# A change to a kernel

A Trainium2 kernel in raw Bass. Each change is traced through the code before it is run; then its result is given, and at the end why.

## The inputs

The reference program's inputs, by name, type and shape:

~~~text
x: float32 [8, 128, 256]
fside_S2_0: float32 [128]
ctx_2048: float32 [8, 128, 256]
L0_attn_Wq: float32 [256, 256]
L0_attn_bq: float32 [256]
L0_attn_Bq: float32 [16, 256]
L0_attn_Aq: float32 [256, 16]
L0_attn_Wk: float32 [256, 256]
L0_attn_bk: float32 [256]
L0_attn_Bk: float32 [16, 256]
L0_attn_Ak: float32 [256, 16]
L0_attn_Wv: float32 [256, 256]
L0_attn_bv: float32 [256]
L0_attn_Bv: float32 [16, 256]
L0_attn_Av: float32 [256, 16]
L0_attn_Wo: float32 [256, 256]
L0_attn_bo: float32 [256]
L0_attn_Bo: float32 [16, 256]
L0_attn_Ao: float32 [256, 16]
L0_xattn_k: float32 [16, 256]
L0_ffn_wg: float32 [256, 8]
L0_ffn_w1: float32 [8, 128, 256]
L0_ffn_w2: float32 [8, 256, 128]
~~~

## The kernel

This version passes the check below. Parts that the changes do not touch are left out, as marked.

~~~python
from contextlib import ExitStack
import concourse.bass as bass
from concourse import mybir
F32 = mybir.dt.float32
F32R = mybir.dt.float32r
I32 = mybir.dt.int32
ALU = mybir.AluOpType
ACT = mybir.ActivationFunctionType
AX = mybir.AxisListType
B = 8
S = 128
D = 256
C = D // 128
HEADS, HD = 16, 16
GH = 4
TILES = 2
CHUNKS = B * C
RANK = 16
LORA = 8.0 / RANK
SCALE = HD ** -0.5
NH = 16
CH = S // NH
E, TOP, HID = 8, 4, 128
EPS = 1e-5
ROOT_ONE, ROOT_MANY = 3, 4
MATS = 4
Q, K, V, O = range(MATS)
HALVES = 2
HB = B // HALVES
CONV_BUFS = 4
TOEP_SLOTS = CONV_BUFS
XT_BUFS = 4
EXPERT_BUFS = 4
HID_BUFS = 4
ROOT_AT, GUESS_AT = 7, 5
LAST_ROOT_AT, LAST_GUESS_AT = 4, 4
WHOLE = E - 3
WARM, WARM_ON = 6, 3
GROUP = 32
AHEAD = 2
FFN_W = C * E * HID + E * D
W_PARTS = 8
W_PART = FFN_W // W_PARTS
HMASK, IDENT, BLOCK, TRI, CONSTS = 0, 4, 132, 260, 324
def program(nc, x, xT, ctx_rows, ctx_cols, WT, lora_mats, bqk, bvo, skip_bias, toep, ffnT, wgT, consts, out):
    with ExitStack() as stack:
        def sb(name, shape, dt=F32):
            return stack.enter_context(nc.sbuf_tensor(name, shape, dt))
        def sem(name):
            return stack.enter_context(nc.semaphore(name))
# ... lines 51 to 62 left out
        ffn_hi = sb("ffn_hi", [128, FFN_W], F32R)
        ffn_lo = sb("ffn_lo", [128, FFN_W], F32R)
# ... lines 65 to 70 left out
        earlier = const_sb[:, TRI:TRI + E * E]
# ... lines 72 to 88 left out
        x2 = x_sb
        stats = sb("stats", [S, HB, 6])
        moments = sb("moments", [S, HB, 2])
        nw_h = sb("nw_h", [S, HB])
        nw_a = sb("nw_a", [S, HB])
        rstd = sb("rstd", [S, HB])
        logs = sb("logs", [S, HB])
        three_halves = sb("three_halves", [S, HB])
        minus_one = sb("minus_one", [S, HB])
        offset = sb("offset", [S, HB])
        final_offset = sb("final_offset", [S, 2])
        x1_offset = sb("x1_offset", [S, 1])
        vT = sb("vT", [128, B, C, S])
        skip_ctx = sb("skip_ctx", [S, B, D])
        gated = direct = skip_ctx
        z = sb("z", [128, 2, HB * C * CH * CH])
        mixT = vT
        x2T = kM[:].rearrange("p u c w s -> p u (c w s)")
        x2T_hi = sb("x2T_hi", [128, C, B * S], F32R)
        x2T_lo = sb("x2T_lo", [128, C, B * S], F32R)
# ... lines 109 to 119 left out
        hT_hi = sb("hT_hi", [HID, HID_BUFS, 2 * S], F32R)
        hT_lo = sb("hT_lo", [HID, HID_BUFS, 2 * S], F32R)
        final = x1
        bank = [stack.enter_context(nc.psum_tensor(f"bank{i}", [128, 512], F32)) for i in range(8)]
# ... lines 124 to 127 left out
        ps_hidden, ps_expert = bank[3:5], [*bank[0:3], bank[5]]
# ... lines 129 to 150 left out
        var_ready, logged, guessed, newton = sem("var_ready"), sem("logged"), sem("guessed"), sem("newton")
# ... lines 152 to 156 left out
        kv_ready, conv_done, z_ready, mixT_ready = sem("kv_ready"), sem("conv_done"), sem("z_ready"), sem("mixT_ready")
        mix_done, x2_summed, x2_ready = sem("mix_done"), sem("x2_summed"), sem("x2_ready")
        x2T_done, x2T_ready, gate_done, gating, gate_exp = (
            sem("x2T_done"), sem("x2T_ready"), sem("gate_done"),
            sem("gating"), sem("gate_exp"))
        gate_apart = sem("gate_apart")
        w_hi_ready, w_lo_ready, x2T_split, h_split, skip_ready = (
            sem("w_hi_ready"), sem("w_lo_ready"), sem("x2T_split"), sem("h_split"), sem("skip_ready"))
        h_done, h_ready, expert_done, combined = sem("h_done"), sem("h_ready"), sem("expert_done"), sem("combined")
        final_ready, last_ready, final_mean, final_at = sem("final_ready"), sem("last_ready"), sem("final_mean"), sem("final_at")
        def half(n):
            return slice(HB * n, HB * n + HB)
        def w1(t, c, e):
            return t[:, c * E * HID + e * HID:c * E * HID + (e + 1) * HID]
        def w2(t, e):
            return t[:, C * E * HID + e * D:C * E * HID + (e + 1) * D]
        block = stack.enter_context(nc.Block())
        @block.sync
        def _(sp):
            sp.dma_start(kv[0:2 * GROUP, 0], lora_mats[0:2 * GROUP]).then_inc(ld_lora[0], 16)
            sp.dma_start(w_sb[:, Q], WT[:, Q]).then_inc(ld_w[Q], 16)
            sp.dma_start(w_sb[:, K], WT[:, K]).then_inc(ld_w[K], 16)
            sp.dma_start(xT_sb[:, 0], xT[0]).then_inc(ld_xT[0], 16)
            sp.wait_ge(ld_w[K], 16)
            sp.dma_start(w_sb[:, V:], WT[:, V:]).then_inc(ld_w[2], 16)
            sp.dma_start(xT_sb[:, 1], xT[1]).then_inc(ld_xT[1], 16)
            sp.dma_start(const_sb[:, IDENT:], consts[:, IDENT:]).then_inc(ld_const, 16)
            sp.dma_start(bvo_sb[:], bvo.partition_broadcast(128)).then_inc(ld_bvo, 16)
            sp.dma_start(x_sb[:], x.rearrange("b s d -> s b d")).then_inc(ld_x, 16)
            for b in range(2, XT_BUFS):
                sp.dma_start(xT_sb[:, b], xT[b]).then_inc(ld_xT[b], 16)
            sp.dma_start(ctx_r[:], ctx_rows.rearrange("b s d -> s b d")).then_inc(ld_ctx_rows, 16)
            sp.dma_start(ffn_sb[:], ffnT[:, 0:FFN_W // 2]).then_inc(ld_ffn, 16)
            sp.dma_start(ctx_c[:], ctx_cols).then_inc(ld_ctx_cols, 16)
            for b in range(XT_BUFS, B):
                sp.wait_ge(v_done, b - XT_BUFS + 1)
                sp.dma_start(xT_sb[:, b % XT_BUFS], xT[b]).then_inc(ld_xT[b % XT_BUFS], 16)
            for u in range(TOEP_SLOTS):
                sp.dma_start(toep_sb[:, u], toep[u]).then_inc(ld_toep[u], 16)
            sp.dma_start(wg_sb[:], wgT).then_inc(ld_wg, 16)
            sp.wait_ge(w_lo_ready, W_PARTS // 2)
            sp.dma_start(ffn_sb[:], ffnT[:, FFN_W // 2:]).then_inc(ld_ffn, 16)
            for n in range(HALVES):
                with sp.Fori(TOEP_SLOTS if n == 0 else 0, NH - TOEP_SLOTS + 1, TOEP_SLOTS) as i:
                    for u in range(TOEP_SLOTS):
                        sp.wait_ge(conv_done, NH * n + i + u - TOEP_SLOTS + 1)
                        sp.dma_start(toep_sb[:, u], toep[bass.ds(i + u, 1)].rearrange("o p k m -> (o p) k m")
                                     ).then_inc(ld_toep[u], 16)
            for b in range(B - 2):
                sp.wait_ge(final_ready, b + 1)
                sp.dma_start(out[b], final[:, b]).then_inc(stored, 16)
            sp.wait_ge(last_ready, 1)
            sp.dma_start(out[B - 2], final[:, B - 2]).then_inc(stored, 16)
            sp.wait_ge(stored, 16 * B)
        @block.scalar
        def _(act):
# ... lines 213 to 216 left out
            def qk_out(m):
# ... lines 218 to 221 left out
                nc.scalar.activation(qT[:, b % 2, c], ps[:, 2 * at * S:(2 * at + 1) * S], ACT.Identity,
                                     bias=bq_scaled[:, c:c + 1], scale=SCALE).then_inc(qk_ready, 1)
                nc.scalar.activation(kT[:, b % 2, c], ps[:, (2 * at + 1) * S:(2 * at + 2) * S], ACT.Identity,
                                     bias=bqk_sb[:, K, c:c + 1]).then_inc(qk_ready, 1)
            def exp(n, t):
                b, c = n // C, n % C
# ... lines 228 to 240 left out
            def vT_out(b):
                act.wait_ge(vT_done, b + 1)
                nc.scalar.copy(vT[:, b].rearrange("p c s -> p (c s)"), ps_v[:, D:2 * D]).then_inc(vT_ready, 1)
            def log_variance(call, n, at=0):
                act.wait_ge(var_ready, call + 1)
                nc.scalar.activation(logs[:, at:at + n], nw_h[:, at:at + n], ACT.Ln, scale=-2.0).then_inc(logged, 1)
            def guess_root(call, n, at=0):
                act.wait_ge(logged, call + 1)
                nc.scalar.activation(rstd[:, at:at + n], logs[:, at:at + n], ACT.Exp, scale=-0.5).then_inc(guessed, 1)
            def weights_hi(part, second):
                nc.scalar.copy(ffn_hi[:, bass.ds(W_PART * part, W_PART)],
                               ffn_sb[:, bass.ds(W_PART * (part - W_PARTS // 2 * second), W_PART)]).then_inc(w_hi_ready, 1)
            nc.scalar.preload_act_table_set("natural_log_exp_and_others")
            act.wait_ge(warm_ready, 1)
# ... lines 255 to 302 left out
            def x2_norm(n):
                act.wait_ge(offset_ready if n == 0 else offset_here, 1)
                for q in range(HB):
                    nc.scalar.activation(x2[:, HB * n + q], x2[:, HB * n + q], ACT.Identity, bias=offset[:, q:q + 1],
                                         scale=rstd[:, q:q + 1]).then_inc(x2_ready, 1)
            def x2T_out(n):
                for q in range(2):
                    for t in (x2T, x2T_hi):
                        pair = 2 * n + q
                        act.wait_ge(x2T_done, pair + 1)
                        nc.scalar.copy(t[:].rearrange("p c (b s) -> p c b s", b=B)[:, :, 2 * pair:2 * pair + 2, :],
                                       ps_turn[q][:].rearrange("p (b c s) -> p c b s", b=2, c=C)).then_inc(x2T_ready, 1)
            def final_norm(p):
                act.wait_ge(final_at, p + 1)
                for u in range(2):
                    nc.scalar.activation(final[:, 2 * p + u], x2[:, 2 * p + u], ACT.Identity, bias=final_offset[:, u:u + 1],
                                         scale=rstd[:, u:u + 1]).then_inc(final_ready, 1)
            def gate_exponent(n):
                act.wait_ge(gating, GATING_OPS * n + GATE_SHIFTED)
                nc.scalar.activation(soft[:, half(n)], soft[:, half(n)], ACT.Exp).then_inc(gate_exp, 1)
            def relu(k, e, first=False):
                act.wait_ge(h_done, k + 1)
                if not first:
                    act.wait_ge(h_split, k - HID_BUFS + 1)
                    act.wait_ge(expert_done, k - HID_BUFS + 1)
                for t in (hT, hT_hi):
                    nc.scalar.activation(t[:, e % HID_BUFS], ps_hidden[e % 2][:, 0:2 * S], ACT.Relu).then_inc(h_ready, 1)
            x2_norm(0)
            x2T_out(0)
            for e in range(E):
                relu(e, e, e < HID_BUFS)
                if e == 1:
                    gate_exponent(0)
            relu(E, 0)
            log_variance(B + 1, HB)
            guess_root(B + 1, HB)
            relu(E + 1, 1)
            x2_norm(1)
            relu(E + 2, 2)
            relu(E + 3, 3)
            relu(E + 4, 4)
            x2T_out(1)
            log_variance(B + 2, 2)
            guess_root(B + 2, 2)
            for k in range(E + 5, E * B // 2):
                if k > 2 * E and k % E == (GUESS_AT if k < E * (B // 2 - 1) else LAST_GUESS_AT):
                    log_variance(B + 1 + k // E, 2)
                    guess_root(B + 1 + k // E, 2)
                relu(k, k % E)
                if k == 2 * E:
                    gate_exponent(1)
                if k % E == 1 and k > E + 1:
                    final_norm(k // E - 2)
            final_norm(B // 2 - 2)
            log_variance(B + B // 2 + 1, 2, 2)
            guess_root(B + B // 2 + 1, 2, 2)
            act.wait_ge(last_ready, 2)
            act.dma_start(out[B - 1], final[:, B - 1]).then_inc(stored, 16)
        @block.gpsimd
        def _(pool):
            nc.gpsimd.memset(vz[:], 0.0).then_inc(cleared, 1)
            nc.gpsimd.memset(three_halves[:], 1.5).then_inc(cleared, 1)
            nc.gpsimd.memset(minus_one[:], -1.0).then_inc(cleared, 1)
            def mask_keys(m):
                b, c = m // C, m % C
# ... lines 368 to 370 left out
                nc.gpsimd.tensor_tensor(
                    kM[:, b % 2, c], kT[:, b % 2, c].unsqueeze(1).to_broadcast([128, GH, S]),
                    head_mask.unsqueeze(2).to_broadcast([128, GH, S]), ALU.mult).then_inc(kM_ready, 1)
            def inverse_root(call):
                at = ROOT_ONE * call
                hv, a, y = nw_h[:, 0:1], nw_a[:, 0:1], rstd[:, 0:1]
                pool.wait_ge(guessed, call + 1)
                nc.gpsimd.tensor_tensor(a, y, y, ALU.mult).then_inc(newton, 1)
                pool.wait_ge(newton, at + 1)
                nc.gpsimd.tensor_scalar(a, a, hv, 1.5, ALU.mult, ALU.add).then_inc(newton, 1)
                pool.wait_ge(newton, at + 2)
                nc.gpsimd.tensor_tensor(y, y, a, ALU.mult).then_inc(newton, 1)
            def inverse_roots(call, at, n):
                hv, a, y = nw_h[:, 0:n], nw_a[:, 0:n], rstd[:, 0:n]
                pool.wait_ge(guessed, call + 1)
                nc.gpsimd.tensor_tensor(a, y, y, ALU.mult).then_inc(newton, 1)
                pool.wait_ge(newton, at + 1)
                nc.gpsimd.tensor_tensor(a, a, hv, ALU.mult).then_inc(newton, 1)
                pool.wait_ge(newton, at + 2)
                nc.gpsimd.tensor_tensor(a, a, three_halves[:, 0:n], ALU.add).then_inc(newton, 1)
                pool.wait_ge(newton, at + 3)
                nc.gpsimd.tensor_tensor(y, y, a, ALU.mult).then_inc(newton, 1)
            def row_offset():
                pool.wait_ge(newton, ROOT_ONE * B + ROOT_MANY)
                nc.gpsimd.tensor_tensor(offset[:], moments[:, :, 0], rstd[:], ALU.mult).then_inc(offset_mult, 1)
                pool.wait_ge(offset_mult, 1)
                nc.gpsimd.tensor_tensor(offset[:], offset[:], minus_one[:], ALU.mult).then_inc(offset_ready, 1)
            def base(b, slot):
                pool.wait_ge(direct_ready, b + 1)
                nc.gpsimd.tensor_tensor(x1[:, b], x1_now[:, slot], direct[:, b], ALU.add).then_inc(base_ready, 1)
            def products(n, h, slot, first=False):
                k = NH * n + h
                if not first:
# ... lines 404 to 411 left out
            def with_bias(b):
                nc.gpsimd.tensor_tensor(x_sb[:, b], x_sb[:, b], bvo_sb[:, 1], ALU.add).then_inc(xb_ready, 1)
            def skip_rows(b):
                nc.gpsimd.tensor_scalar(skip_ctx[:, b], ctx_r[:, b], skip_sb[:, 0:1], None, ALU.mult).then_inc(skip_ready, 1)
            def gate_direct(b, slot):
                pool.wait_ge(skip_ready, b + 1)
                pool.wait_ge(x1_ready, b + 1)
                nc.gpsimd.tensor_tensor(gated[:, b], x1_now[:, slot], skip_ctx[:, b], ALU.mult).then_inc(gated_ready, 1)
            def weights_lo(part, second):
                pool.wait_ge(w_hi_ready, part + 1)
# ... lines 422 to 460 left out
            def x1_offset_here(b):
                pool.wait_ge(newton, ROOT_ONE * (b + 1))
                nc.gpsimd.tensor_scalar(x1_offset[:], moments[:, 0, 0:1], rstd[:, 0:1], -1.0, ALU.mult, ALU.mult
                                        ).then_inc(x1_offset_ready, 1)
# ... lines 465 to 495 left out
                products(1, NH - CONV_BUFS + u, u)
            weights_lo(W_PARTS - 1, 1)
            def split_x2T(pair):
                pool.wait_ge(x2T_ready, 2 * pair + 2)
                at = lambda t: t[:, :, 2 * S * pair:2 * S * (pair + 1)]
                nc.gpsimd.tensor_tensor(at(x2T_lo), at(x2T), at(x2T_hi).bitcast(F32), ALU.subtract).then_inc(x2T_split, 1)
            def split_hidden(k, e, first=False):
                pool.wait_ge(h_ready, 2 * k + 2)
                if not first:
                    pool.wait_ge(expert_done, k - HID_BUFS + 1)
                u = e % HID_BUFS
                nc.gpsimd.tensor_tensor(hT_lo[:, u], hT[:, u], hT_hi[:, u].bitcast(F32), ALU.subtract).then_inc(h_split, 1)
            def gates_apart(n):
                every_pair = [S, HB, E, E]
                theirs = gate[:, half(n)].unsqueeze(2).to_broadcast(every_pair)
                own = gate[:, half(n)].unsqueeze(3).to_broadcast(every_pair)
                pool.wait_ge(gating, GATING_OPS * n + 1)
                nc.gpsimd.tensor_tensor(apart[:, half(n)].rearrange("p b (e f) -> p b e f", e=E), theirs, own, ALU.subtract
                                        ).then_inc(gate_apart, 1)
            def final_offsets(p):
                pool.wait_ge(newton, ROOT_ONE * B + ROOT_MANY * (p + 2))
                if p > 0:
                    pool.wait_ge(final_ready, 2 * p)
                nc.gpsimd.tensor_tensor(final_offset[:], moments[:, 0:2, 0], rstd[:, 0:2], ALU.mult).then_inc(final_mean, 1)
                pool.wait_ge(final_mean, p + 1)
                nc.gpsimd.tensor_tensor(final_offset[:], final_offset[:], minus_one[:, 0:2], ALU.mult).then_inc(final_at, 1)
            split_x2T(0)
            split_x2T(1)
            gates_apart(0)
            for e in range(E):
                split_hidden(e, e, e < HID_BUFS)
            split_hidden(E, 0)
            split_hidden(E + 1, 1)
            split_hidden(E + 2, 2)
            split_hidden(E + 3, 3)
            split_hidden(E + 4, 4)
            split_x2T(2)
            split_hidden(E + 5, 5)
            split_x2T(3)
            for k in range(E + 6, E * B // 2):
                split_hidden(k, k % E)
                if k == E + 7:
                    gates_apart(1)
                p = k // E
                if k % E == (ROOT_AT if p < B // 2 - 1 else LAST_ROOT_AT):
                    inverse_roots(B + 1 + p, ROOT_ONE * B + ROOT_MANY * p, 2)
                    final_offsets(p - 1)
        @block.vector
        def _(dve):
            def row(t, b):
                return t[:, bass.ds(b, 1), :].rearrange("p o d -> p (o d)")
            def statistics(rows, at=0):
                n = len(rows)
                dve.drain()
                for u, r in enumerate(rows):
                    nc.vector.bn_stats(stats[:, at + u], r)
                variances(n, at)
            def variances(n, at=0):
                cols = slice(at, at + n)
                dve.drain()
                for u in range(n):
                    nc.vector.bn_aggr(moments[:, at + u], stats[:, at + u])
                dve.drain()
                nc.vector.tensor_scalar(nw_h[:, cols], moments[:, cols, 1], EPS, -0.5, ALU.add, ALU.mult
                                        ).then_inc(var_ready, 1)
            def root_here(call, n, at=0):
                done = 3 * (call > B + 1)
                hv, a, y = nw_h[:, at:at + n], nw_a[:, at:at + n], rstd[:, at:at + n]
                dve.wait_ge(guessed, call + 1)
                nc.vector.tensor_tensor(a, y, y, ALU.mult).then_inc(rooted, 1)
                dve.wait_ge(rooted, done + 1)
                nc.vector.tensor_tensor(a, a, hv, ALU.mult).then_inc(rooted, 1)
                dve.wait_ge(rooted, done + 2)
                nc.vector.scalar_tensor_tensor(out=y, in0=a, scalar=1.5, in1=y, op0=ALU.add, op1=ALU.mult).then_inc(rooted, 1)
                dve.wait_ge(rooted, done + 3)
            def layernorm(rows, outs, ready, at=0):
                for u, (r, o) in enumerate(zip(rows, outs)):
                    nc.vector.tensor_scalar(o, r, moments[:, at + u, 0:1], rstd[:, at + u:at + u + 1], ALU.subtract,
                                            ALU.mult).then_inc(ready, 1)
            def x1_norm(b):
                dve.wait_ge(newton, ROOT_ONE * (b + 1))
                if b >= 2:
                    dve.wait_ge(base_ready, b - 1)
                layernorm([x1[:, b]], [x1_now[:, b % 2]], x1_ready)
# ... lines 580 to 592 left out
            def row_bound(n, t):
# ... lines 594 to 597 left out
                nc.vector.tensor_reduce(bound[:, c, t], ps_heads[c][t][:].rearrange("p (h k) -> p h k", h=GH), AX.X,
                                        ALU.max, negate=True).then_inc(bound_ready, 1)
            def inverse(b):
                dve.wait_ge(probs_ready, 2 * C * (b + 1))
# ... lines 602 to 611 left out
            def inv_out(b):
                dve.wait_ge(inv_turned, b + 1)
                nc.vector.tensor_copy(invT[:], ps_attn[:, D:2 * D]).then_inc(invT_ready, 1)
# ... lines 615 to 751 left out
            def issue(ins):
                ins.then_inc(gating, 1)
            def settled(n, count):
                dve.wait_ge(gating, GATING_OPS * n + count)
            def gate_order(n):
                h = half(n)
                dve.wait_ge(gate_done, n + 1)
                parts = ps_gates[n][:, 0:HB * 2 * E].rearrange("p (b t e) -> p b t e", b=HB, t=2)
                issue(nc.vector.tensor_reduce(gate[:, h], parts.rearrange("p b t e -> p b e t"), AX.X, ALU.add))
                settled(n, 1)
                issue(nc.vector.tensor_reduce(top[:, h], gate[:, h], AX.X, ALU.max))
                settled(n, 2)
                issue(nc.vector.tensor_tensor(soft[:, h], gate[:, h], top[:, h].unsqueeze(2).to_broadcast(full),
                                              ALU.subtract))
            def gate_rank(n):
                h = half(n)
                dve.wait_ge(gate_apart, n + 1)
                issue(nc.vector.scalar_tensor_tensor(out=ties[:, h], in0=apart[:, h], scalar=0.0,
                                                     in1=earlier.unsqueeze(1).to_broadcast([S, HB, E * E]),
                                                     op0=ALU.is_equal, op1=ALU.mult))
                settled(n, 4)
                issue(nc.vector.scalar_tensor_tensor(out=above[:, h], in0=apart[:, h], scalar=0.0, in1=ties[:, h],
                                                     op0=ALU.is_gt, op1=ALU.add))
                settled(n, 5)
                issue(nc.vector.tensor_reduce(rank[:, h], above[:, h].rearrange("p b (e f) -> p b e f", e=E), AX.X, ALU.add))
            def gate_soft(n):
                h = half(n)
                settled(n, 6)
                issue(nc.vector.tensor_scalar(chosen[:, h], rank[:, h], float(TOP), None, ALU.is_lt))
                dve.wait_ge(gate_exp, n + 1)
                issue(nc.vector.scalar_tensor_tensor(out=soft[:, h], in0=rank[:, h], scalar=float(TOP), in1=soft[:, h],
                                                     op0=ALU.is_lt, op1=ALU.mult))
                settled(n, 8)
                issue(nc.vector.tensor_reduce(total[:, h], soft[:, h], AX.X, ALU.add))
                settled(n, 9)
                issue(nc.vector.reciprocal(total[:, h], total[:, h]))
            def gate_weight(n):
                h = half(n)
                settled(n, 10)
                issue(nc.vector.tensor_tensor(soft[:, h], soft[:, h], total[:, h].unsqueeze(2).to_broadcast(full), ALU.mult))
                settled(n, 11)
                issue(nc.vector.scalar_tensor_tensor(out=weight[:, h], in0=soft[:, h], scalar=1.0, in1=soft[:, h],
                                                     op0=ALU.add, op1=ALU.subtract))
                settled(n, 12)
                issue(nc.vector.tensor_tensor(weight[:, h], weight[:, h], chosen[:, h], ALU.mult))
                settled(n, 13)
            def combine(p, e, first=False):
                k = E * p + e
                dve.wait_ge(expert_done, k + 1)
                for u in range(2):
                    if not first:
                        dve.wait_ge(combined, 2 * k + u - 1)
                    nc.vector.scalar_tensor_tensor(
                        out=row(x2, 2 * p + u), in0=ps_expert[e % EXPERT_BUFS][:, u * D:(u + 1) * D],
                        scalar=row(weight, 2 * p + u)[:, e:e + 1], in1=row(x2, 2 * p + u),
                        op0=ALU.mult, op1=ALU.add).then_inc(combined, 1)
            gate_order(0)
            x2_sum(2)
            x2_sum(3)
            gate_rank(0)
            gate_soft(0)
            nc.vector.bn_stats(stats[:, 0], x2[:, HB])
            gate_weight(0)
            nc.vector.bn_stats(stats[:, 1], x2[:, HB + 1])
            for e in range(E):
                combine(0, e, e == 0)
                if e < 2:
                    nc.vector.bn_stats(stats[:, e + 2], x2[:, HB + e + 2])
                if e == 2:
                    variances(HB)
                if e == 4:
                    root_here(B + 1, HB)
                    nc.vector.scalar_tensor_tensor(out=offset[:], in0=moments[:, :, 0], scalar=-1.0, in1=rstd[:],
                                                   op0=ALU.mult, op1=ALU.mult).then_inc(offset_here, 1)
            dve.wait_ge(x2_ready, B)
            statistics([x2[:, 0], x2[:, 1]])
            for e in range(6):
                combine(1, e)
            gate_order(1)
            combine(1, 6)
            gate_rank(1)
            combine(1, 7)
            gate_soft(1)
            gate_weight(1)
            for p in range(2, B // 2):
                for e in range(E if p < B // 2 - 1 else WHOLE):
                    combine(p, e)
                    if e == 0:
                        dve.wait_ge(final_at, p - 1)
                        statistics([x2[:, 2 * p - 2], x2[:, 2 * p - 1]])
            def combine_batch(e, u):
                k = E * (B // 2 - 1) + e
                b = B - 2 + u
                dve.wait_ge(expert_done, k + 1 + e - WHOLE + u)
                dve.wait_ge(combined, 2 * k - 1 + u)
                nc.vector.scalar_tensor_tensor(
                    out=x2[:, b], in0=ps_by_batch[e - WHOLE][u][:, 0:D], scalar=weight[:, b, e:e + 1], in1=x2[:, b],
                    op0=ALU.mult, op1=ALU.add).then_inc(combined, 1)
            def batch_stats(u):
                dve.wait_ge(combined, E * B - 1 + u)
                nc.vector.bn_stats(stats[:, 2 + u], x2[:, B - 2 + u])
            for e in range(WHOLE, E - 1):
                combine_batch(e, 0)
                combine_batch(e, 1)
            combine_batch(E - 1, 0)
            batch_stats(0)
            combine_batch(E - 1, 1)
            batch_stats(1)
            variances(2, at=2)
            root_here(B + B // 2 + 1, 2, at=2)
            layernorm([x2[:, B - 2], x2[:, B - 1]], [final[:, B - 2], final[:, B - 1]], last_ready, 2)
        @block.tensor
        def _(pe):
            mm = nc.tensor.matmul
            turn_block = nc.tensor.transpose
            pe.wait_ge(warm_ready, 1)
            def warming(count):
                for _ in range(count):
                    mm(bank[0][:, 0:S], warm[:], warm[:], start=True, stop=True)
            def lora():
                for ready in ld_lora:
                    pe.wait_ge(ready, 16)
                for c in range(C):
                    for m in range(MATS):
                        last = mm(ps_lora[m][:, c * D:(c + 1) * D], lora_sb[m][:, c * 128:(c + 1) * 128],
                                  lora_sb[m][:, D:2 * D], start=True, stop=True)
                last.then_inc(lora_done, 1)
            def project_qk(m):
                b, c = m // C, m % C
# ... lines 881 to 887 left out
                for mat in (Q, K):
                    if m == 0:
                        pe.wait_ge(w_ready, mat + 1)
                    for d in range(C):
                        last = mm(ps[:, (2 * at + mat) * S:(2 * at + mat + 1) * S], w_sb[:, mat, d, c * 128:(c + 1) * 128],
                                  xT_sb[:, b % XT_BUFS, d], start=(d == 0), stop=(d == C - 1))
                last.then_inc(qk_done, 1)
            def project_v(b):
                if b > 0:
# ... lines 897 to 899 left out
                for d in range(C):
                    last = mm(ps_v[:, 0:D], xT_sb[:, b % XT_BUFS, d], w_sb[:, V, d], start=(d == 0), stop=(d == C - 1))
                last.then_inc(v_done, 1)
            def scores(n):
                b, c = n // C, n % C
# ... lines 905 to 912 left out
                for t in range(TILES):
                    rows = slice(64 * t, 64 * t + 64)
                    mm(ps_heads[c][t][:], qT[rows, b % 2, c], kM[rows, b % 2, c].rearrange("p w s -> p (w s)"), start=True,
                       stop=True).then_inc(scores_done, 1)
            def turn(n, t):
                c = n % C
                pe.wait_ge(probs_ready, 2 * n + t + 1)
                for r in range(GH):
                    last = turn_block(ps_heads[c][t][:, r * S:(r + 1) * S], probs[:, c, t, r * S:(r + 1) * S], ident)
                last.then_inc(turned_done, 1)
            def weigh(n):
                b, c = n // C, n % C
# ... lines 925 to 1038 left out
            def turn_mix(pair):
                for b in (2 * pair, 2 * pair + 1):
                    for c in range(C):
                        at = (b % 2) * D + c * 128
                        last = turn_block(ps_turn[b // 2 % 2][:, at:at + 128], mixT[:, b, c], ident)
                last.then_inc(mix_done, 1)
            def turn_x2(n):
                for b in range(HB * n, HB * n + HB):
                    pe.wait_ge(x2_ready, b + 1)
                    for c in range(C):
                        at = (b % 2) * D + c * 128
                        last = turn_block(ps_turn[b // 2 % 2][:, at:at + 128], x2[:, b, c * 128:(c + 1) * 128], ident)
                    if b % 2:
                        last.then_inc(x2T_done, 1)
            def gate_rows(n, first, count):
                pe.wait_ge(wg_lo_ready, 1)
                pe.wait_ge(x2T_split, 2 * n + (first + count) // 2)
                for q in range(first, first + count):
                    tokens = slice((HB * n + q) * S, (HB * n + q + 1) * S)
                    at = 2 * E * q
                    whole = lambda c, start, stop: mm(ps_gates[n][:, at:at + 2 * E], x2T_hi[:, c, tokens],
                                                      wg_parts[:, c].rearrange("p t e -> p (t e)"), start=start, stop=stop)
                    whole(0, True, False)
                    for c in range(C):
                        mm(ps_gates[n][:, at:at + E], x2T_lo[:, c, tokens], wg_parts[:, c, 0], start=False, stop=False)
                    last = whole(1, False, True)
                if first + count == HB:
                    last.then_inc(gate_done, 1)
            for u in range(CONV_BUFS):
                convolve(NH + u, u)
# ... lines 1069 to 1076 left out
            for u in range(CONV_BUFS):
                convolve(2 * NH - CONV_BUFS + u, u)
                if u == 1:
                    turn_x2(0)
            def passes(out, hi, lo, rhs_hi, rhs_lo, start, stop):
                mm(out, lo, rhs_hi, start=start, stop=False)
                mm(out, hi, rhs_lo, start=False, stop=False)
                return mm(out, hi, rhs_hi, start=False, stop=stop)
            def hidden(p, e, first=False):
                k = E * p + e
                if e == 0:
                    pe.wait_ge(x2T_split, p + 1)
                if not first:
                    pe.wait_ge(h_ready, 2 * k - 2)
                for c in range(C):
                    at = lambda t: t[:, c, bass.ds(2 * S * p, 2 * S)]
                    last = passes(ps_hidden[e % 2][:, 0:2 * S], w1(ffn_hi, c, e), w1(ffn_lo, c, e), at(x2T_hi), at(x2T_lo),
                                  c == 0, c == C - 1)
                last.then_inc(h_done, 1)
            def expert(p, e, first=False):
                k = E * p + e
                pe.wait_ge(h_split, k + 1)
                if not first:
                    pe.wait_ge(combined, 2 * (k - EXPERT_BUFS) + 2)
                for u in range(2):
                    at = lambda t: t[:, e % HID_BUFS, u * S:(u + 1) * S]
                    last = passes(ps_expert[e % EXPERT_BUFS][:, u * D:(u + 1) * D], at(hT_hi), at(hT_lo), w2(ffn_hi, e),
                                  w2(ffn_lo, e), True, True)
                last.then_inc(expert_done, 1)
            pe.wait_ge(w_lo_ready, W_PARTS)
            hidden(0, 0, True)
            hidden(0, 1, True)
            pe.wait_ge(z_ready, 2 * NH - CONV_BUFS + 1)
            gate_rows(0, 0, HB)
            pe.wait_ge(mixT_ready, 2 * NH)
            pe.wait_ge(x2T_ready, 4)
            turn_mix(B // 4)
            turn_mix(B // 4 + 1)
            pe.wait_ge(z_ready, 2 * NH)
            def hidden_and_expert(p, e, first=False, last=False):
                if not last or e + AHEAD < E:
                    hidden(p + (e + AHEAD) // E, (e + AHEAD) % E)
                expert(p + e // E, e % E, first)
            for e in range(E + 2):
                if e == 3:
                    pe.wait_ge(gating, 1)
                hidden_and_expert(0, e, e < EXPERT_BUFS)
            for e in range(2, E + 2):
                hidden(1 + (e + AHEAD) // E, (e + AHEAD) % E)
                if e == 6:
                    gate_rows(1, 2, 2)
                expert(1 + e // E, e % E)
                if e == 2:
                    turn_x2(1)
                if e == 5:
                    gate_rows(1, 0, 2)
            for e in range(2, E + 2):
                hidden_and_expert(2, e)
            for e in range(2, WHOLE):
                hidden_and_expert(B // 2 - 1, e, last=True)
            def expert_by_batch(e):
                k = E * (B // 2 - 1) + e
                pe.wait_ge(h_split, k + 1)
                pe.wait_ge(combined, 2 * (k - EXPERT_BUFS) + 2)
                for u in range(2):
                    rows = lambda t: t[:, e % HID_BUFS, u * S:(u + 1) * S]
                    passes(ps_by_batch[e - WHOLE][u][:, 0:D], rows(hT_hi), rows(hT_lo), w2(ffn_hi, e), w2(ffn_lo, e), True,
                           True).then_inc(expert_done, 1)
            pe.wait_ge(x2T_ready, 8)
            pe.wait_ge(gating, GATING_OPS + 1)
            hidden(B // 2 - 1, E - 1)
            pe.wait_ge(h_ready, E * B - 2)
            for e in range(WHOLE, E):
                expert_by_batch(e)
CLEARED = 3
GATE_SHIFTED = 3
GATING_OPS = 13
INS = ["x", "xT", "ctx_rows", "ctx_cols", "WT", "lora_mats", "bqk", "bvo", "skip_bias", "toep", "ffnT", "wgT",
       "consts"]
def kernel(**inputs):
# ... lines 1157 to 1197 left out
    args = [nc.dram_tensor(f"in_{n}", arrays[f"in_{n}"].shape, mybir.dt.from_np(arrays[f"in_{n}"].dtype),
                           kind="ExternalInput").ap() for n in INS]
    out = nc.dram_tensor("out", (B, S, D), F32, kind="ExternalOutput").ap()
# ... lines 1201 to 1204 left out
~~~

## The check

Each version is built for the chip and then run in the instruction-level simulator with its race detector on. The run must end, and the outputs must be finite and agree with the reference within bounds. A version can fail by a data race, a semaphore race, a deadlock, NaN or inf, wrong values, a read of memory that it has not written, or a refusal by the build. The simulator fills memory that was never written with NaN and refuses most reads of bytes that still belong to an earlier tile.

## Change 1, to the kernel above

~~~diff
--- before.py
+++ after.py
@@ -32,12 +32,15 @@
 XT_BUFS = 4
 EXPERT_BUFS = 4
 HID_BUFS = 4
-ROOT_AT, GUESS_AT = 7, 5
+ROOT_AT, GUESS_AT = 7, 6
 LAST_ROOT_AT, LAST_GUESS_AT = 4, 4
 WHOLE = E - 3
 WARM, WARM_ON = 6, 3
 GROUP = 32
 AHEAD = 2
+UNITS = E * B // 2
+PAIRED = UNITS // HALVES
+NARROW = 2
 FFN_W = C * E * HID + E * D
 W_PARTS = 8
 W_PART = FFN_W // W_PARTS
@@ -96,7 +99,7 @@
         three_halves = sb("three_halves", [S, HB])
         minus_one = sb("minus_one", [S, HB])
         offset = sb("offset", [S, HB])
-        final_offset = sb("final_offset", [S, 2])
+        final_offset = sb("final_offset", [S, HB])
         x1_offset = sb("x1_offset", [S, 1])
         vT = sb("vT", [128, B, C, S])
         skip_ctx = sb("skip_ctx", [S, B, D])
@@ -170,6 +173,16 @@
             return t[:, c * E * HID + e * HID:c * E * HID + (e + 1) * HID]
         def w2(t, e):
             return t[:, C * E * HID + e * D:C * E * HID + (e + 1) * D]
+        def unit(k):
+            return (k % 2, k // 2) if k < PAIRED else (k // E, k % E)
+        def hidden_part(k):
+            p, e = unit(k)
+            at = 2 * S * p if k < PAIRED else 0
+            return ps_hidden[e % 2][:, at:at + 2 * S]
+        def hidden_count(k):
+            if k < 2 * NARROW:
+                return 1 + k // 2 + NARROW * (k % 2)
+            return NARROW + 1 + k // 2 if k < PAIRED else NARROW + PAIRED // 2 + 1 + k - PAIRED
         block = stack.enter_context(nc.Block())
         @block.sync
         def _(sp):
@@ -312,50 +325,55 @@
                         act.wait_ge(x2T_done, pair + 1)
                         nc.scalar.copy(t[:].rearrange("p c (b s) -> p c b s", b=B)[:, :, 2 * pair:2 * pair + 2, :],
                                        ps_turn[q][:].rearrange("p (b c s) -> p c b s", b=2, c=C)).then_inc(x2T_ready, 1)
-            def final_norm(p):
-                act.wait_ge(final_at, p + 1)
-                for u in range(2):
-                    nc.scalar.activation(final[:, 2 * p + u], x2[:, 2 * p + u], ACT.Identity, bias=final_offset[:, u:u + 1],
-                                         scale=rstd[:, u:u + 1]).then_inc(final_ready, 1)
+            def final_norm(call, first, count, at=0):
+                act.wait_ge(final_at, call + 1)
+                for u in range(count):
+                    nc.scalar.activation(final[:, first + u], x2[:, first + u], ACT.Identity,
+                                         bias=final_offset[:, at + u:at + u + 1], scale=rstd[:, at + u:at + u + 1]
+                                         ).then_inc(final_ready, 1)
             def gate_exponent(n):
                 act.wait_ge(gating, GATING_OPS * n + GATE_SHIFTED)
                 nc.scalar.activation(soft[:, half(n)], soft[:, half(n)], ACT.Exp).then_inc(gate_exp, 1)
-            def relu(k, e, first=False):
-                act.wait_ge(h_done, k + 1)
-                if not first:
+            def relu(k):
+                act.wait_ge(h_done, hidden_count(k))
+                if k >= HID_BUFS:
                     act.wait_ge(h_split, k - HID_BUFS + 1)
                     act.wait_ge(expert_done, k - HID_BUFS + 1)
                 for t in (hT, hT_hi):
-                    nc.scalar.activation(t[:, e % HID_BUFS], ps_hidden[e % 2][:, 0:2 * S], ACT.Relu).then_inc(h_ready, 1)
+                    nc.scalar.activation(t[:, k % HID_BUFS], hidden_part(k), ACT.Relu).then_inc(h_ready, 1)
             x2_norm(0)
             x2T_out(0)
-            for e in range(E):
-                relu(e, e, e < HID_BUFS)
-                if e == 1:
-                    gate_exponent(0)
-            relu(E, 0)
+            relu(0)
+            relu(2)
+            gate_exponent(0)
+            relu(1)
+            relu(3)
+            for k in range(4, E + 1):
+                relu(k)
             log_variance(B + 1, HB)
             guess_root(B + 1, HB)
-            relu(E + 1, 1)
+            relu(E + 1)
             x2_norm(1)
-            relu(E + 2, 2)
-            relu(E + 3, 3)
-            relu(E + 4, 4)
+            for k in range(E + 2, E + 6):
+                relu(k)
             x2T_out(1)
-            log_variance(B + 2, 2)
-            guess_root(B + 2, 2)
-            for k in range(E + 5, E * B // 2):
-                if k > 2 * E and k % E == (GUESS_AT if k < E * (B // 2 - 1) else LAST_GUESS_AT):
-                    log_variance(B + 1 + k // E, 2)
-                    guess_root(B + 1 + k // E, 2)
-                relu(k, k % E)
-                if k == 2 * E:
+            for k in range(E + 6, UNITS):
+                if k == PAIRED + GUESS_AT:
+                    log_variance(B + 2, HB)
+                    guess_root(B + 2, HB)
+                if k == PAIRED + E + LAST_GUESS_AT:
+                    log_variance(B + 3, 2)
+                    guess_root(B + 3, 2)
+                relu(k)
+                if k == PAIRED:
                     gate_exponent(1)
-                if k % E == 1 and k > E + 1:
-                    final_norm(k // E - 2)
-            final_norm(B // 2 - 2)
-            log_variance(B + B // 2 + 1, 2, 2)
-            guess_root(B + B // 2 + 1, 2, 2)
+                if k == PAIRED + E + 1:
+                    final_norm(0, 0, 2)
+                if k == PAIRED + E + 2:
+                    final_norm(0, 2, 2, 2)
+            final_norm(1, HB, 2)
+            log_variance(B + 4, 2, 2)
+            guess_root(B + 4, 2, 2)
             act.wait_ge(last_ready, 2)
             act.dma_start(out[B - 1], final[:, B - 1]).then_inc(stored, 16)
         @block.gpsimd
@@ -499,11 +517,11 @@
                 pool.wait_ge(x2T_ready, 2 * pair + 2)
                 at = lambda t: t[:, :, 2 * S * pair:2 * S * (pair + 1)]
                 nc.gpsimd.tensor_tensor(at(x2T_lo), at(x2T), at(x2T_hi).bitcast(F32), ALU.subtract).then_inc(x2T_split, 1)
-            def split_hidden(k, e, first=False):
-                pool.wait_ge(h_ready, 2 * k + 2)
-                if not first:
+            def split_hidden(k):
+                pool.wait_ge(h_ready, 2 * (2 * NARROW if 0 < k < 2 * NARROW - 1 else k + 1))
+                if k >= HID_BUFS:
                     pool.wait_ge(expert_done, k - HID_BUFS + 1)
-                u = e % HID_BUFS
+                u = k % HID_BUFS
                 nc.gpsimd.tensor_tensor(hT_lo[:, u], hT[:, u], hT_hi[:, u].bitcast(F32), ALU.subtract).then_inc(h_split, 1)
             def gates_apart(n):
                 every_pair = [S, HB, E, E]
@@ -512,34 +530,34 @@
                 pool.wait_ge(gating, GATING_OPS * n + 1)
                 nc.gpsimd.tensor_tensor(apart[:, half(n)].rearrange("p b (e f) -> p b e f", e=E), theirs, own, ALU.subtract
                                         ).then_inc(gate_apart, 1)
-            def final_offsets(p):
-                pool.wait_ge(newton, ROOT_ONE * B + ROOT_MANY * (p + 2))
-                if p > 0:
-                    pool.wait_ge(final_ready, 2 * p)
-                nc.gpsimd.tensor_tensor(final_offset[:], moments[:, 0:2, 0], rstd[:, 0:2], ALU.mult).then_inc(final_mean, 1)
-                pool.wait_ge(final_mean, p + 1)
-                nc.gpsimd.tensor_tensor(final_offset[:], final_offset[:], minus_one[:, 0:2], ALU.mult).then_inc(final_at, 1)
+            def final_offsets(call, n):
+                pool.wait_ge(newton, ROOT_ONE * B + ROOT_MANY * (call + 2))
+                if call > 0:
+                    pool.wait_ge(final_ready, HB)
+                nc.gpsimd.tensor_tensor(final_offset[:, 0:n], moments[:, 0:n, 0], rstd[:, 0:n], ALU.mult
+                                        ).then_inc(final_mean, 1)
+                pool.wait_ge(final_mean, call + 1)
+                nc.gpsimd.tensor_tensor(final_offset[:, 0:n], final_offset[:, 0:n], minus_one[:, 0:n], ALU.mult
+                                        ).then_inc(final_at, 1)
             split_x2T(0)
             split_x2T(1)
             gates_apart(0)
-            for e in range(E):
-                split_hidden(e, e, e < HID_BUFS)
-            split_hidden(E, 0)
-            split_hidden(E + 1, 1)
-            split_hidden(E + 2, 2)
-            split_hidden(E + 3, 3)
-            split_hidden(E + 4, 4)
+            for k in (0, 2, 1, 3):
+                split_hidden(k)
+            for k in range(4, E + 6):
+                split_hidden(k)
             split_x2T(2)
-            split_hidden(E + 5, 5)
             split_x2T(3)
-            for k in range(E + 6, E * B // 2):
-                split_hidden(k, k % E)
-                if k == E + 7:
+            for k in range(E + 6, UNITS):
+                split_hidden(k)
+                if k == PAIRED - 1:
                     gates_apart(1)
-                p = k // E
-                if k % E == (ROOT_AT if p < B // 2 - 1 else LAST_ROOT_AT):
-                    inverse_roots(B + 1 + p, ROOT_ONE * B + ROOT_MANY * p, 2)
-                    final_offsets(p - 1)
+                if k == PAIRED + ROOT_AT:
+                    inverse_roots(B + 2, ROOT_ONE * B + ROOT_MANY, HB)
+                    final_offsets(0, HB)
+                if k == PAIRED + E + LAST_ROOT_AT:
+                    inverse_roots(B + 3, ROOT_ONE * B + 2 * ROOT_MANY, 2)
+                    final_offsets(1, 2)
         @block.vector
         def _(dve):
             def row(t, b):
@@ -795,14 +813,15 @@
                 settled(n, 12)
                 issue(nc.vector.tensor_tensor(weight[:, h], weight[:, h], chosen[:, h], ALU.mult))
                 settled(n, 13)
-            def combine(p, e, first=False):
-                k = E * p + e
+            def combine(k):
+                p, e = unit(k)
+                since = 2 if k < PAIRED else 1
                 dve.wait_ge(expert_done, k + 1)
                 for u in range(2):
-                    if not first:
-                        dve.wait_ge(combined, 2 * k + u - 1)
+                    if k >= 2:
+                        dve.wait_ge(combined, 2 * (k - since) + u + 1)
                     nc.vector.scalar_tensor_tensor(
-                        out=row(x2, 2 * p + u), in0=ps_expert[e % EXPERT_BUFS][:, u * D:(u + 1) * D],
+                        out=row(x2, 2 * p + u), in0=ps_expert[k % EXPERT_BUFS][:, u * D:(u + 1) * D],
                         scalar=row(weight, 2 * p + u)[:, e:e + 1], in1=row(x2, 2 * p + u),
                         op0=ALU.mult, op1=ALU.add).then_inc(combined, 1)
             gate_order(0)
@@ -813,32 +832,41 @@
             nc.vector.bn_stats(stats[:, 0], x2[:, HB])
             gate_weight(0)
             nc.vector.bn_stats(stats[:, 1], x2[:, HB + 1])
-            for e in range(E):
-                combine(0, e, e == 0)
-                if e < 2:
-                    nc.vector.bn_stats(stats[:, e + 2], x2[:, HB + e + 2])
-                if e == 2:
+            for k in range(E):
+                combine(k)
+                if k < 2:
+                    nc.vector.bn_stats(stats[:, k + 2], x2[:, HB + k + 2])
+                if k == 2:
                     variances(HB)
-                if e == 4:
+                if k == 4:
                     root_here(B + 1, HB)
                     nc.vector.scalar_tensor_tensor(out=offset[:], in0=moments[:, :, 0], scalar=-1.0, in1=rstd[:],
                                                    op0=ALU.mult, op1=ALU.mult).then_inc(offset_here, 1)
-            dve.wait_ge(x2_ready, B)
-            statistics([x2[:, 0], x2[:, 1]])
-            for e in range(6):
-                combine(1, e)
+            for k in range(E, E + 6):
+                combine(k)
             gate_order(1)
-            combine(1, 6)
+            combine(E + 6)
             gate_rank(1)
-            combine(1, 7)
+            combine(E + 7)
             gate_soft(1)
             gate_weight(1)
-            for p in range(2, B // 2):
-                for e in range(E if p < B // 2 - 1 else WHOLE):
-                    combine(p, e)
-                    if e == 0:
-                        dve.wait_ge(final_at, p - 1)
-                        statistics([x2[:, 2 * p - 2], x2[:, 2 * p - 1]])
+            dve.wait_ge(x2_ready, B)
+            combine(PAIRED)
+            for b in range(2):
+                dve.wait_ge(combined, 2 * (PAIRED - 2) + b + 1)
+                nc.vector.bn_stats(stats[:, b], x2[:, b])
+            combine(PAIRED + 1)
+            for b in range(2, HB):
+                dve.wait_ge(combined, 2 * (PAIRED - 2) + b + 1)
+                nc.vector.bn_stats(stats[:, b], x2[:, b])
+            combine(PAIRED + 2)
+            variances(HB)
+            for k in range(PAIRED + 3, PAIRED + E + 1):
+                combine(k)
+            dve.wait_ge(final_at, 1)
+            statistics([x2[:, HB], x2[:, HB + 1]])
+            for k in range(PAIRED + E + 1, PAIRED + E + WHOLE):
+                combine(k)
             def combine_batch(e, u):
                 k = E * (B // 2 - 1) + e
                 b = B - 2 + u
@@ -858,7 +886,7 @@
             combine_batch(E - 1, 1)
             batch_stats(1)
             variances(2, at=2)
-            root_here(B + B // 2 + 1, 2, at=2)
+            root_here(B + 4, 2, at=2)
             layernorm([x2[:, B - 2], x2[:, B - 1]], [final[:, B - 2], final[:, B - 1]], last_ready, 2)
         @block.tensor
         def _(pe):
@@ -1082,30 +1110,35 @@
                 mm(out, lo, rhs_hi, start=start, stop=False)
                 mm(out, hi, rhs_lo, start=False, stop=False)
                 return mm(out, hi, rhs_hi, start=False, stop=stop)
-            def hidden(p, e, first=False):
-                k = E * p + e
-                if e == 0:
-                    pe.wait_ge(x2T_split, p + 1)
-                if not first:
-                    pe.wait_ge(h_ready, 2 * k - 2)
+            def first_layer(out, e, tokens):
                 for c in range(C):
-                    at = lambda t: t[:, c, bass.ds(2 * S * p, 2 * S)]
-                    last = passes(ps_hidden[e % 2][:, 0:2 * S], w1(ffn_hi, c, e), w1(ffn_lo, c, e), at(x2T_hi), at(x2T_lo),
+                    last = passes(out, w1(ffn_hi, c, e), w1(ffn_lo, c, e), x2T_hi[:, c, tokens], x2T_lo[:, c, tokens],
                                   c == 0, c == C - 1)
                 last.then_inc(h_done, 1)
-            def expert(p, e, first=False):
-                k = E * p + e
-                pe.wait_ge(h_split, k + 1)
-                if not first:
+            def hidden_both(e):
+                pe.wait_ge(h_ready, 4 * (e - 1))
+                first_layer(ps_hidden[e % 2][:], e, slice(0, HB * S))
+            def hidden(k):
+                p, e = unit(k)
+                if k >= PAIRED:
+                    if e == 0:
+                        pe.wait_ge(x2T_split, p + 1)
+                    pe.wait_ge(h_ready, 2 * k - 4 if k == PAIRED else 2 * k - 2)
+                first_layer(hidden_part(k), e, slice(2 * S * p, 2 * S * (p + 1)))
+            def expert(k):
+                p, e = unit(k)
+                pe.wait_ge(h_split, 3 if k == 1 else k + 1)
+                if k >= EXPERT_BUFS:
                     pe.wait_ge(combined, 2 * (k - EXPERT_BUFS) + 2)
                 for u in range(2):
-                    at = lambda t: t[:, e % HID_BUFS, u * S:(u + 1) * S]
-                    last = passes(ps_expert[e % EXPERT_BUFS][:, u * D:(u + 1) * D], at(hT_hi), at(hT_lo), w2(ffn_hi, e),
+                    at = lambda t: t[:, k % HID_BUFS, u * S:(u + 1) * S]
+                    last = passes(ps_expert[k % EXPERT_BUFS][:, u * D:(u + 1) * D], at(hT_hi), at(hT_lo), w2(ffn_hi, e),
                                   w2(ffn_lo, e), True, True)
                 last.then_inc(expert_done, 1)
             pe.wait_ge(w_lo_ready, W_PARTS)
-            hidden(0, 0, True)
-            hidden(0, 1, True)
+            pe.wait_ge(x2T_split, 1)
+            hidden(0)
+            hidden(2)
             pe.wait_ge(z_ready, 2 * NH - CONV_BUFS + 1)
             gate_rows(0, 0, HB)
             pe.wait_ge(mixT_ready, 2 * NH)
@@ -1113,27 +1146,29 @@
             turn_mix(B // 4)
             turn_mix(B // 4 + 1)
             pe.wait_ge(z_ready, 2 * NH)
-            def hidden_and_expert(p, e, first=False, last=False):
-                if not last or e + AHEAD < E:
-                    hidden(p + (e + AHEAD) // E, (e + AHEAD) % E)
-                expert(p + e // E, e % E, first)
-            for e in range(E + 2):
-                if e == 3:
-                    pe.wait_ge(gating, 1)
-                hidden_and_expert(0, e, e < EXPERT_BUFS)
-            for e in range(2, E + 2):
-                hidden(1 + (e + AHEAD) // E, (e + AHEAD) % E)
-                if e == 6:
-                    gate_rows(1, 2, 2)
-                expert(1 + e // E, e % E)
-                if e == 2:
+            hidden(1)
+            hidden(3)
+            expert(0)
+            hidden_both(2)
+            expert(1)
+            expert(2)
+            pe.wait_ge(gating, 1)
+            expert(3)
+            for e in range(2, E - 1):
+                hidden_both(e + 1)
+                expert(2 * e)
+                if e == 5:
                     turn_x2(1)
-                if e == 5:
-                    gate_rows(1, 0, 2)
-            for e in range(2, E + 2):
-                hidden_and_expert(2, e)
-            for e in range(2, WHOLE):
-                hidden_and_expert(B // 2 - 1, e, last=True)
+                expert(2 * e + 1)
+            gate_rows(1, 0, 2)
+            hidden(PAIRED)
+            gate_rows(1, 2, 2)
+            expert(PAIRED - 2)
+            hidden(PAIRED + 1)
+            expert(PAIRED - 1)
+            for k in range(PAIRED, PAIRED + E + WHOLE):
+                hidden(k + AHEAD)
+                expert(k)
             def expert_by_batch(e):
                 k = E * (B // 2 - 1) + e
                 pe.wait_ge(h_split, k + 1)
@@ -1144,8 +1179,8 @@
                            True).then_inc(expert_done, 1)
             pe.wait_ge(x2T_ready, 8)
             pe.wait_ge(gating, GATING_OPS + 1)
-            hidden(B // 2 - 1, E - 1)
-            pe.wait_ge(h_ready, E * B - 2)
+            hidden(UNITS - 1)
+            pe.wait_ge(h_ready, 2 * UNITS - 2)
             for e in range(WHOLE, E):
                 expert_by_batch(e)
 CLEARED = 3
~~~

### Trace

1. Hunks in order.
 - Constants: `GUESS_AT` goes from 5 to 6. `UNITS` = 32, `PAIRED` = 16 and `NARROW` = 2 are new.
 - `final_offset` grows from [S, 2] to [S, HB], 8 bytes more per partition.
 - New `unit`, `hidden_part` and `hidden_count` map a unit k to a pair and an expert, to a half of bank 3 or 4, and to a value of `h_done`.
 - ScalarE: `relu` is issued for units 0, 2, 1, 3, 4, ...; `final_norm` is regrouped; `h_ready`, `h_done` and `guessed` are touched.
 - GpSimd: `split_hidden` takes the same order with new `h_ready` targets; `split_x2T(2)` moves; one 4-wide root replaces two.
 - VectorE: `combine(k)` alternates pairs 0 and 1; the statistics of batches 0 to 3 move after `combine(PAIRED)`.
 - TensorE: `hidden_both(e)` writes a whole 512-column bank; `hidden(k)` loses its `h_ready` wait for k < 16; the issue order is rewritten.

2. Unit numbers and `h_done`. `unit(0)` = (0,0), `unit(1)` = (1,0), `unit(2)` = (0,1), `unit(3)` = (1,1), `unit(15)` = (1,7), `unit(16)` = (2,0). TensorE issues hidden(0), hidden(2), hidden(1), hidden(3), then `hidden_both` for 2 to 7, then hidden(16). `hidden_count` gives 1, 3, 2, 4 for k = 0, 1, 2, 3, then 5 for 4 and 5, 10 for 14 and 15, and 11 for 16. All of these match the issue order, so each relu waits for the right production.

3. Shape of the wide matmul. `ps_hidden[e % 2][:]` is [128, 512] in fp32, exactly one 2 KiB bank, and the moving slice is `slice(0, HB * S)`, 512 columns. This is the limit of one matmul and is legal.

4. Accumulation bits. hidden(1) starts with `start=True` in columns 256:512 of bank 3, where hidden(0) has a result in 0:256. The Trainium skill says that a first matmul clears bits over the bank and not data. The group of hidden(0) has ended, so its data stays. No value is lost there.

5. Does anything hold hidden(1) until relu(0) has read bank 3? `hidden(k)` waits only under `if k >= PAIRED`. Between hidden(2) and hidden(1) TensorE waits on `z_ready`, `wg_lo_ready`, `x2T_split` 2, `mixT_ready` and `x2T_ready` 4. In ScalarE's printed stream `x2T_out(0)` comes before `relu(0)`, so `x2T_ready` 4 does not show that relu(0) has run. The increments of `z_ready` and `mixT_ready` lie in left-out code (query, gather), which comes before the expert phase; none of the printed waits there carries `h_ready`. So a ScalarE read of bank 3, columns 0:256, and a TensorE write of columns 256:512 appear unordered. The skill counts two engines in one bank and quadrant as a collision even on disjoint columns. This is one suspicion of a bank conflict, resting partly on unseen code.

6. Does `hidden_both(2)` wait for both readers of bank 3? It writes `ps_hidden[0][:]`, all 512 columns, so relu(0) (columns 0:256) and relu(1) (columns 256:512) must both have finished. Its wait is `pe.wait_ge(h_ready, 4 * (e - 1))`, that is 4. ScalarE's order is `relu(0)`, `relu(2)`, `gate_exponent(0)`, `relu(1)`, `relu(3)`, each adding 2. So `h_ready` is 2 after relu(0), 4 after relu(2), 6 after relu(1), 8 after relu(3). The value 4 means units 0 and 2, not 0 and 1.

7. Can another wait cover it? TensorE's instructions before are hidden(1), hidden(3) and `expert(0)`. `expert(0)` waits `h_split` 1. That increment comes from `split_hidden(0)`, whose target is `2 * (k + 1)` = 2, since 0 fails `0 < k`. `expert(0)` has no `combined` wait because k < `EXPERT_BUFS`. The target of 8 applies to `split_hidden(2)` and `split_hidden(1)`, whose increments are only awaited at `expert(1)` (`h_split` 3), which is issued after `hidden_both(2)`. So nothing orders relu(1) before the overwrite.

8. How wide is the window? relu(1) stands behind `gate_exponent(0)`, which waits `gating` 3, three VectorE operations after `gate_done`. Meanwhile TensorE needs only `h_ready` 4 and `h_split` 1, both reachable before that. So `hidden_both(2)` may write columns 256:512 of bank 3 before or while the two activations of relu(1) read them. These are the same bytes, from different engines, with no edge. Step 5 is a weaker form of the same gap; this one needs no unseen line.

9. `hidden_both(3)`: it waits for `h_ready` 8 and overwrites bank 4, read by relu(2) and relu(3). 8 covers all four. `hidden_both(4)` waits 12, units up to 5, which covers bank 3's units 4 and 5. `hidden_both(7)` waits 24, through unit 11. hidden(16) waits 28, through unit 13, the last on bank 3; hidden(17) waits 32. Only the first wide write is short.

10. Deadlock check. `gate_exponent(0)` needs `gating` 3, which follows `gate_rows(0, 0, HB)`, issued before hidden(1). relu(13) needs `expert_done` 10; `turn_x2(1)` follows expert(10), so `x2T_out(1)` finds its data. `gate_rows(1, 2, 2)` precedes expert(14), so `gate_order(1)` and `gates_apart(1)` can proceed. No cycle appears.

11. `combine` and the roots. For k = 2 the wait is `combined` 1 + u, the same pair's last update; for k = 16 it names unit 15, past which all are ordered. The 4-wide root starts at `newton` 28 and ends at 32, matching `final_offsets(0, HB)`; the next ends at 36. `final_ready` reaches 4 and then 6, enough for the stores.

12. Weighing. The bookkeeping is otherwise consistent and the run should not hang. The first fault met is the unordered pair around bank 3: possibly hidden(1) against relu(0), and, on the printed lines alone, `hidden_both(2)` against relu(1). With the race detector on, the missing edge should be reported as a data race before wrong values reach the output comparison.

Verdict before the run: it fails with a data race (chance of passing: 4 in 100).

### Result

The version failed with a data race.

~~~text
PsumBankConflict: PSUM bank conflict (core 0): PE WRITE(bank3) and the earlier Activation READ(bank3) both use PSUM bank 3, partitions 0-31, and nothing orders them: the earlier instruction is Activation instruction #230 and engine PE is only synchronized with Activation instructions through #228.
Prior Instruction I-540 : ACT Activation out=[dt.float32r@hT_hi_set:[[1024, 128], [1, 256]]] in=[dt.float32@bank3_set:[[512, 128], [1, 256]], 0, 1, 0] func=ActivationFunctionType.Relu  update:S[h_ready]++1
Current Instruction I-2973 :  PE Matmult wait:S[z_ready]>=32 out=[dt.float32@bank3_set+256:[[512, 128], [1, 256]]] in=[dt.float32r@x2T_hi_set+256:[[2048, 128], [1, 256]], dt.float32r@ffn_lo_set:[[4096, 128], [1, 128]]] start_tensor_calc=True stop_tensor_calc=False tile_size=(128, 128) tile_position=(0, 0) 
~~~

## Trying a fix

Step 5 found the reported pair: I-540, Activation #230, is the `hT_hi` write of relu(0), and I-2973, waiting for `z_ready` 32, opens hidden(1) at `bank3_set+256`. PE knows Activation only through #228. hidden(3) needs relu(2) likewise, and step 6's wait must become 6.

~~~diff
--- before.py
+++ after.py
@@ -1117,5 +1117,5 @@
                 last.then_inc(h_done, 1)
             def hidden_both(e):
-                pe.wait_ge(h_ready, 4 * (e - 1))
+                pe.wait_ge(h_ready, 2 * NARROW + 2 if e == NARROW else 4 * (e - 1))
                 first_layer(ps_hidden[e % 2][:], e, slice(0, HB * S))
             def hidden(k):
@@ -1125,4 +1125,6 @@
                         pe.wait_ge(x2T_split, p + 1)
                     pe.wait_ge(h_ready, 2 * k - 4 if k == PAIRED else 2 * k - 2)
+                elif p > 0:
+                    pe.wait_ge(h_ready, k + 1)
                 first_layer(hidden_part(k), e, slice(2 * S * p, 2 * S * (p + 1)))
             def expert(k):
~~~

hidden(1) now waits for `h_ready` 2, hidden(3) for 4 and `hidden_both(2)` for 6, the counts after relu(0), relu(2) and relu(1). No cycle should follow: relu(0) and relu(2) need only products already issued, and relu(1) needs hidden(1) and `gating` 3, fed by the earlier gate rows. Later wide writes keep sufficient counts. The remaining risk is a second bank conflict in left-out bank assignments, or another fault hidden by the first. Chance of passing: 85 in 100.

The patched version passed the check.

The pass bears out that the reported pair is now ordered. The waits for 2, 4 and 6 are real edges at the exact counts, so the patch cures the fault and keeps the wide matmuls. It gives up the overlap of those three writes with the reads they now await. The waits for 4 and 6 answer no message and were not tested alone, and the patched version was not run on a chip.

## Why change 1 failed

The deciding rule is the Trainium skill's: two engines in one PSUM bank and quadrant at once collide even on disjoint columns, raising an error and mostly corrupting the reader. A run on the chip would be harmed if the accesses overlap. Before the change banks 3 and 4 each held one 256-column tile of `hidden`, and every `hidden` after the first two waited for `2 * k - 2`, past the relu of its bank's previous unit.

The trace in hindsight. The forecast was right. Step 5's doubt about left-out producers of `z_ready` and `mixT_ready` is settled by "only synchronized with Activation instructions through #228". Step 8 is false in "a weaker form of the same gap": step 5's pair is the one reported, disjoint columns collide as well, and it needs an edge of its own, since a wait before `hidden_both(2)` comes too late for `hidden(1)`. Steps 6 and 7 found a second missing edge, which the patched version closes with a wait for 6; no message reports that pair. Step 5 did not carry its finding to `hidden(3)` against `relu(2)` in bank 4, which the patched version also orders. Step 12 is therefore false in "otherwise consistent": a third edge was missing, outside bank 3.

To carry over. When a change puts a second tile into the other half of a PSUM bank, check that each TensorE write there is ordered, directly or through other waits, against every other engine's access to the same bank and quadrant, whichever columns it touches, and recount completion targets in the consumer's new issue order.
